# A change to a kernel

A Trainium2 kernel in Tile for eight cores. Each change is traced through the code before it is run; then its result is given, and at the end why.

## The inputs

From the reference program:

~~~python
kernel_name = 'mk_macaron_d2_jaxref_r4_4a4f8f'
~~~

The reference program's inputs, by name, type and shape, before any split over the cores:

~~~text
L0_attn_x: bfloat16 [8, 512, 256]
L0_attn_Wq: bfloat16 [256, 256]
L0_attn_bq: bfloat16 [256]
L0_attn_Wk: bfloat16 [256, 256]
L0_attn_bk: bfloat16 [256]
L0_attn_Wv: bfloat16 [256, 256]
L0_attn_bv: bfloat16 [256]
L0_attn_Wo: bfloat16 [256, 256]
L0_attn_bo: bfloat16 [256]
L0_attn_gamma: bfloat16 [256]
L0_attn_beta: bfloat16 [256]
L0_ffn_w_freq_real: bfloat16 [256, 256]
L0_ffn_w_freq_imag: bfloat16 [256, 256]
L0_ffn_bias: bfloat16 [256]
L1_attn_w_in: bfloat16 [256, 1024]
L1_attn_conv_w: bfloat16 [512, 1, 4]
L1_attn_conv_b: bfloat16 [512]
L1_attn_w_xproj: bfloat16 [512, 32]
L1_attn_w_dt: bfloat16 [512, 512]
L1_attn_b_dt: bfloat16 [512]
L1_attn_A_log: bfloat16 [512, 16]
L1_attn_D: bfloat16 [512]
L1_attn_w_out: bfloat16 [512, 256]
L1_attn_ln_g: bfloat16 [256]
L1_attn_ln_b: bfloat16 [256]
L1_ffn_gate_w: bfloat16 [8, 256]
L1_ffn_gate_b: bfloat16 [8]
L1_ffn_w0: bfloat16 [8, 512, 256]
L1_ffn_b0: bfloat16 [8, 512]
L1_ffn_w1: bfloat16 [8, 512, 256]
L1_ffn_b1: bfloat16 [8, 512]
L1_ffn_w2: bfloat16 [8, 256, 512]
L1_ffn_b2: bfloat16 [8, 256]
~~~

## The kernel

This version passes the check below.

~~~python
import numpy as np
import ml_dtypes
from concourse import mybir
import concourse.bass as bass
f32 = mybir.dt.float32
bf = mybir.dt.bfloat16
hf = mybir.dt.float16
f32r = mybir.dt.float32r
i32 = mybir.dt.int32
AF = mybir.ActivationFunctionType
ALU = mybir.AluOpType
AX = mybir.AxisListType
ET = mybir.EngineType
NT = 4
TPC = 2
NCH = NT // TPC
TN = TPC * 128
BUFS = {"big8": 4, "s4": 6, "H": 3, "CH": 3, "act": 2, "sil": 3,
        "xr0": 3, "xr1": 3, "tf0": 3, "tf1": 3, "xn0": 1, "xn1": 1, "xT0": 1, "xT1": 1, "wT0": 1, "wT1": 1,
        "xb0": 1, "xb1": 1, "zs0": 1, "zs1": 1, "ub0": 1, "ub1": 1, "ut0": 1, "ut1": 1, "dt0": 1, "dt1": 1,
        "fin0": 1, "fin1": 1}
def input_shard_spec():
    return {"L0_attn_x": (("core_a", "core_b", "hbm"), None, None)}
def _consts():
    n = np.arange(256)
    ang = 2.0 * np.pi * ((n[:, None] * n[None, :]) % 256) / 256.0
    C, S = np.cos(ang), np.sin(ang)
    t = lambda m: m.reshape(2, 128, 256).transpose(1, 0, 2).reshape(128, 512)
    bones = np.zeros((128, 4))
    for j in range(4):
        bones[32 * j:32 * j + 32, j] = 1.0
    cb = np.concatenate([np.eye(128), bones, np.zeros((128, 4))], axis=1).astype(ml_dtypes.bfloat16)
    pos = np.arange(512, dtype=np.float32)[:, None]
    div = np.exp(np.arange(0, 256, 2, dtype=np.float32) * np.float32(-np.log(10000.0) / 256))
    pe = np.zeros((512, 256), np.float32)
    pe[:, 0::2] = np.sin(pos * div)
    pe[:, 1::2] = np.cos(pos * div)
    pe = pe.reshape(4, 128, 256).transpose(1, 0, 2).reshape(128, 1024)
    kaug = np.zeros((128, 4), np.float32)
    kaug[0::32, :] = 1.0
    cs = np.concatenate([t(C), t(S)], axis=1).astype(np.float32)
    pk = np.concatenate([pe, kaug], axis=1).astype(np.float32)
    return np.ascontiguousarray(cb), np.ascontiguousarray(cs), np.ascontiguousarray(pk)
def kernel(tc, ins, outs):
    nc = tc.nc
    V, S, G, T = nc.vector, nc.scalar, nc.gpsimd, nc.tensor
    out = outs[0]
    with (
        tc.tile_pool(name="const", bufs=1) as cp,
        tc.tile_pool(name="work", bufs=2) as wp,
        tc.tile_pool(name="psum", bufs=3, space=bass.MemoryType.PSUM) as pp,
    ):
        _n = [0]
        _any = [0]
        def ps(shape, dt=f32, c=0):
            _n[0] += 1
            if c is None:
                _any[0] += 1
                c = 0 if _any[0] % 3 == 0 else 1
            return pp.tile(shape, dt, name="ps%d" % _n[0], tag="ps%d" % c, bufs=4 if c else 2)
        def pacc(shape, dt=f32, c=0):
            _n[0] += 1
            return pp.tile(shape, dt, name="pacc%d" % _n[0], tag="acc%d" % (c % 2), bufs=1)
        def ct(shape, dt, name):
            return cp.tile(shape, dt, name=name)
        def wt(shape, dt, tag, bufs=None):
            _n[0] += 1
            bufs = BUFS.get(tag, bufs)
            if bufs is None:
                return wp.tile(shape, dt, name="%s_%d" % (tag, _n[0]), tag=tag)
            return wp.tile(shape, dt, name="%s_%d" % (tag, _n[0]), tag=tag, bufs=bufs)
        cb_np, cs_np, pk_np = _consts()
        cb_d = nc.inline_tensor(cb_np, name="cbtab")
        cs_d = nc.inline_tensor(cs_np, name="cstab")
        pk_d = nc.inline_tensor(pk_np, name="pktab")
        kp = lambda nme: ins[nme].rearrange("(k p) n -> p k n", p=128)
        warm = ct([128, 1], f32, "warm")
        V.memset(warm[:], 0.0)
        S.activation(warm[:], warm[:], AF.Exp)
        xin = wt([128, 4, 256], bf, "H")
        nc.sync.dma_start(out=xin[:], in_=ins["L0_attn_x"][0].rearrange("(c p) d -> p c d", p=128))
        cs = wt([128, 2, 2, 256], f32r, "s4")
        nc.gpsimd.dma_start(out=cs[:], in_=cs_d[:, :].rearrange("p (t k n) -> p t k n", t=2, k=2))
        wrib = wt([128, 2, 2, 256], bf, "act")
        nc.sync.dma_start(out=wrib[:, 0], in_=kp("L0_ffn_w_freq_real"))
        nc.scalar.dma_start(out=wrib[:, 1], in_=kp("L0_ffn_w_freq_imag"))
        cb = ct([128, 136], bf, "cb")
        nc.sync.dma_start(out=cb[:], in_=cb_d[:, :])
        ident = cb[:, 0:128]
        bones = cb[:, 128:132]
        pe = wt([128, 4, 256], f32, "s4")
        nc.scalar.dma_start(out=pe[:], in_=pk_d[:, 0:1024].rearrange("p (c d) -> p c d", c=4))
        kaug_t = ct([128, 4], f32, "kaug")
        nc.sync.dma_start(out=kaug_t[:], in_=pk_d[:, 1024:1028])
        kaug = kaug_t[:]
        vr = ct([96, 128], bf, "vr")
        V.memset(vr[:], 0.0)
        wqk = wt([128, 2, 2, 256], bf, "act")
        wv = wt([128, 2, 256], bf, "zs0")
        wo = wt([128, 2, 256], bf, "zs1")
        rb = ct([128, 4, 256], bf, "rb")
        pb_ = lambda nme: ins[nme][:].partition_broadcast(128)
        nc.gpsimd.dma_start(out=wqk[:, 0], in_=kp("L0_attn_Wq"))
        nc.gpsimd.dma_start(out=wqk[:, 1], in_=kp("L0_attn_Wk"))
        nc.gpsimd.dma_start(out=rb[:, 0], in_=pb_("L0_ffn_bias"))
        for r, nme in ((82, "L0_attn_bq"), (86, "L0_attn_bk")):
            nc.gpsimd.dma_start(out=vr[r:r + 4].rearrange("g (j i) -> g j i", j=4)[:, :, 1:17],
                                in_=ins[nme].rearrange("(g j i) -> g j i", j=4, i=16))
        cpart = lambda nme: ins[nme].rearrange("(c p) -> c p", p=128)
        nc.sync.dma_start(out=vr[0:32], in_=ins["L1_ffn_b0"].rearrange("e (c p) -> (e c) p", p=128))
        nc.sync.dma_start(out=vr[32:64], in_=ins["L1_ffn_b1"].rearrange("e (c p) -> (e c) p", p=128))
        nc.sync.dma_start(out=vr[80:82], in_=cpart("L0_attn_bv"))
        for r, n_, nme in ((64, 4, "L1_attn_conv_b"), (68, 4, "L1_attn_b_dt"), (72, 4, "L1_attn_D"),
                           (76, 2, "L1_attn_ln_g"), (78, 2, "L1_attn_ln_b")):
            nc.sync.dma_start(out=vr[r:r + n_], in_=cpart(nme))
        nc.gpsimd.dma_start(out=wv[:], in_=kp("L0_attn_Wv"))
        va = wt([128, 4, 16, 32], hf, "dt0")
        G.memset(va[:], 0.0)
        G.memset(va[:, :, :, 16:17], 1.0)
        wqp = wt([128, 2, 2, 4, 4, 32], bf, "s4")
        G.memset(wqp[:], 0.0)
        nc.gpsimd.dma_start(out=wo[:], in_=kp("L0_attn_Wo"))
        nc.gpsimd.dma_start(out=rb[:, 1], in_=pb_("L0_attn_gamma"))
        nc.gpsimd.dma_start(out=rb[:, 2], in_=pb_("L0_attn_beta"))
        nc.gpsimd.dma_start(out=rb[:, 3], in_=pb_("L0_attn_bo"))
        for i in range(2):
            for k in range(2):
                lastq = G.tensor_copy(wqp[:, i, k, :, :, 1:17],
                                      wqk[:, i, k].rearrange("p (g j i) -> p g j i", g=4, j=4))
        with tc.issue_after(lastq.ins):
            gbb = ct([128, 8], bf, "gbb")
            nc.gpsimd.dma_start(out=gbb[:], in_=pb_("L1_ffn_gate_b"))
            gw = ct([8, 256], bf, "gw")
            nc.gpsimd.dma_start(out=gw[:], in_=ins["L1_ffn_gate_w"][:, :])
            b2 = ct([8, 256], bf, "b2")
            nc.gpsimd.dma_start(out=b2[:], in_=ins["L1_ffn_b2"][:, :])
            win = wt([128, 2, 512], bf, "H")
            nc.gpsimd.dma_start(out=win[:], in_=ins["L1_attn_w_in"][:, 0:512].rearrange("(k p) n -> p k n", p=128))
            wz = ct([128, 2, 512], bf, "wz")
            nc.gpsimd.dma_start(out=wz[:], in_=ins["L1_attn_w_in"][:, 512:1024].rearrange("(k p) n -> p k n", p=128))
            cwb = wt([128, 2048], bf, "s4")
            nc.gpsimd.dma_start(out=cwb[:], in_=ins["L1_attn_conv_w"].rearrange("c o k -> (c o k)").partition_broadcast(128))
            wxp = ct([128, 4, 32], bf, "wxp")
            nc.gpsimd.dma_start(out=wxp[:], in_=kp("L1_attn_w_xproj"))
            wdt = ct([128, 4, 512], bf, "wdt")
            nc.gpsimd.dma_start(out=wdt[:], in_=kp("L1_attn_w_dt"))
            alog = ct([128, 4, 16], bf, "alog")
            nc.gpsimd.dma_start(out=alog[:], in_=kp("L1_attn_A_log"))
            wout = ct([128, 4, 256], bf, "wout")
            nc.gpsimd.dma_start(out=wout[:], in_=kp("L1_attn_w_out"))
        w0t, w1t, w2t = [], [], []
        for e in range(8):
            a = ct([128, 2, 512], bf, "w0t%d" % e)
            b = ct([128, 2, 512], bf, "w1t%d" % e)
            c = ct([128, 4, 256], bf, "w2t%d" % e)
            nc.sync.dma_start_transpose(out=a[:], in_=ins["L1_ffn_w0"][e])
            nc.sync.dma_start_transpose(out=b[:], in_=ins["L1_ffn_w1"][e])
            nc.sync.dma_start_transpose(out=c[:], in_=ins["L1_ffn_w2"][e])
            w0t.append(a)
            w1t.append(b)
            w2t.append(c)
        def rsqrt(v, n, tag, E):
            y = wt([128, n], f32, tag + "y")
            a = wt([128, n], f32, tag + "a")
            E.tensor_scalar(y[:].bitcast(i32), v[:].bitcast(i32), -0.5, 1597463007.0, ALU.mult, ALU.add)
            for _ in range(2):
                if E is V:
                    V.scalar_tensor_tensor(a[:], v[:], -0.5, y[:], ALU.mult, ALU.mult)
                    V.tensor_tensor(a[:], a[:], y[:], ALU.mult)
                    V.scalar_tensor_tensor(y[:], a[:], 1.5, y[:], ALU.add, ALU.mult)
                else:
                    E.tensor_tensor(a[:], v[:], y[:], ALU.mult)
                    E.tensor_tensor(a[:], a[:], y[:], ALU.mult)
                    E.tensor_scalar(a[:], a[:], -0.5, 1.5, ALU.mult, ALU.add)
                    E.tensor_tensor(y[:], a[:], y[:], ALU.mult)
            return y
        def stats(aps, tag, E=None, double=False):
            E = E or V
            n = len(aps)
            st = wt([128, n, 6], f32, tag + "st")
            mv = wt([128, n, 2], f32, tag + "mv")
            for i, ap in enumerate(aps):
                V.bn_stats(st[:, i, :], ap)
            for i, ap in enumerate(aps):
                V.bn_aggr(mv[:, i, :], st[:, i, :])
            m = 2 * n if double else n
            v = wt([128, m], f32, tag + "v%d" % m)
            E.tensor_scalar(v[:, 0:n], mv[:, :, 1], 1e-5, None, ALU.add)
            if double:
                E.tensor_scalar(v[:, n:m], mv[:, :, 1], 1.0 + 1e-5, 1e-10, ALU.mult, ALU.add)
            r = rsqrt(v, m, tag + "m%d" % m, E)
            return mv, r
        def transposed(xn, c, evac=None):
            p = ps([128, 2, TN], hf, c)
            for i in range(TPC):
                for k in range(2):
                    T.transpose(p[:, k, i * 128:(i + 1) * 128], xn[:, i, k * 128:(k + 1) * 128], identh[:])
            if evac is not None:
                evac(p)
                return None
            xt = wt([128, 2, TN], hf, "xT%d" % c)
            S.activation(xt[:], p[:], AF.Copy)
            return xt
        mv0, r0 = stats([xin[:, i, :] for i in range(4)], "f4")
        wri = wt([128, 3, 2, 256], f32r, "big8")
        V.tensor_copy(wri[:, 0], wrib[:, 0])
        V.tensor_copy(wri[:, 1], wrib[:, 1])
        V.tensor_scalar(wri[:, 2], wrib[:, 1], -1.0, None, ALU.mult)
        Cm, Sm = cs[:, 0], cs[:, 1]
        identf = ct([128, 128], f32, "identf")
        identh = ct([128, 128], hf, "identh")
        V.tensor_copy(identh[:], ident)
        V.tensor_copy(identf[:], ident)
        pq = wt([128, 2, 2, 256], f32r, "s4")
        for which in range(2):
            p = ps([128, 2, 256], c=which)
            terms = ((0, Cm), (1, Sm)) if which == 0 else ((0, Sm), (2, Cm))
            for m in range(2):
                n = 0
                for t, rh in terms:
                    for kc in range(2):
                        T.matmul(p[:, m], wri[:, t, kc, m * 128:(m + 1) * 128], rh[:, kc], start=(n == 0), stop=(n == 3))
                        n += 1
            if which == 0:
                V.tensor_copy(pq[:, which], p[:])
            else:
                S.activation(pq[:, which], p[:], AF.Copy)
        p = ps([128, 2, 256])
        for m in range(2):
            n = 0
            for t, rh in ((0, Cm), (1, Sm)):
                for kc in range(2):
                    T.matmul(p[:, m], pq[:, t, kc, m * 128:(m + 1) * 128], rh[:, kc], start=(n == 0), stop=(n == 3))
                    n += 1
        M = ct([128, 2, 256], f32r, "M")
        S.activation(M[:], p[:], AF.Copy, scale=0.5 / 256.0)
        V.tensor_scalar(rb[:, 0], rb[:, 0], 0.5, None, ALU.mult)
        def ffn(c, src, dst, st=None, E=None):
            mv, r = st if st is not None else stats([src[:, i, :] for i in range(TPC)], "f%d" % c, E)
            o_ = c * TPC if st is not None else 0
            xn = wt([128, TPC, 256], f32, "tf%d" % c)
            for i in range(TPC):
                V.tensor_scalar(xn[:, i, :], src[:, i, :], mv[:, o_ + i, 0:1], r[:, o_ + i:o_ + i + 1], ALU.subtract, ALU.mult)
            xb_ = wt([128, TPC, 256], f32, "tf%d" % c)
            for i in range(TPC):
                (G if E is G else V).tensor_tensor(xb_[:, i, :], src[:, i, :], rb[:, 0], ALU.add)
            pT = ps([128, 2, TN], c=c)
            for i in range(TPC):
                for k in range(2):
                    T.transpose(pT[:, k, i * 128:(i + 1) * 128], xn[:, i, k * 128:(k + 1) * 128], identf[:])
            xt = wt([128, 2, TN], f32r, "tf%d" % c)
            S.activation(xt[:], pT[:], AF.Copy)
            p = ps([128, TPC, 256], c=c)
            for i in range(TPC):
                for k in range(2):
                    T.matmul(p[:, i], xt[:, k, i * 128:(i + 1) * 128], M[:, k], start=(k == 0), stop=(k == 1))
            V.tensor_tensor(dst[:], p[:], xb_[:], ALU.add)
        X1 = [wt([128, TPC, 256], f32, "xr%d" % c) for c in range(NCH)]
        for c in range(NCH):
            ffn(c, xin[:, c * TPC:(c + 1) * TPC, :], X1[c], st=(mv0, r0))
        pv = ps([128, 96], bf)
        T.transpose(pv[:], vr[:], ident[0:96, 0:96])
        cols = ct([128, 96], f32, "cols")
        V.tensor_copy(cols[:], pv[:])
        V.tensor_tensor(cols[:, 86:90], cols[:, 86:90], kaug, ALU.add)
        b0c, b1c = cols[:, 0:32], cols[:, 32:64]
        cvb, bdt, Dc = cols[:, 64:68], cols[:, 68:72], cols[:, 72:76]
        lng, lnb, bqc, bkc = cols[:, 76:78], cols[:, 78:80], cols[:, 82:86], cols[:, 86:90]
        qk = wt([128, 2, 4, 512], hf, "big8")
        qT, kT = qk[:, 0], qk[:, 1]
        hT = wt([128, 2, 512], hf, "H")
        mv1, r1 = stats([X1[i // TPC][:, i % TPC, :] for i in range(4)], "f4")
        hs = []
        for c in range(NCH):
            h = wt([128, TPC, 256], f32, "tf%d" % c)
            for i in range(TPC):
                V.tensor_scalar(h[:, i, :], X1[c][:, i, :], mv1[:, c * TPC + i, 0:1], r1[:, c * TPC + i:c * TPC + i + 1], ALU.subtract, ALU.mult)
            hb16 = wt([128, TPC, 256], hf, "xn%d" % c)
            V.tensor_tensor(hb16[:], h[:], pe[:, c * TPC:(c + 1) * TPC, :], ALU.add)
            hs.append(h)
            def ev(p, c=c):
                S.activation(hT[:, :, c * TN:(c + 1) * TN], p[:], AF.Copy)
            transposed(hb16, c, evac=ev)
        def qk_proj(g):
            for i, (dst, bc) in enumerate(((qT, bqc), (kT, bkc))):
                p = ps([128, 512], c=1)
                for k in range(2):
                    T.matmul(p[:], wqp[:, i, k, g].rearrange("p j i -> p (j i)"), hT[:, k, :], start=(k == 0), stop=(k == 1))
                V.tensor_scalar(dst[:, g], p[:], bc[:, g:g + 1], None, ALU.add)
        def v_proj():
            for t in range(4):
                p = ps([128, 256], c=1)
                for k in range(2):
                    T.matmul(p[:], hT[:, k, t * 128:(t + 1) * 128], wv[:, k], start=(k == 0), stop=(k == 1))
                V.tensor_copy(va[:, t, :, 0:16], p[:].rearrange("p (h i) -> p h i", h=16))
        last_exp = [None]
        last_nsq = [None]
        def attn_group(c, o, g, pc):
            E = wt([128, 4, 4, TN], bf, "big8")
            n = 512 // TN
            for j0 in (0, 2):
                for th in range(4 // n):
                    pp2 = [ps([128, n, TN], c=None) for jj in range(2)]
                    for q_ in range(n):
                        t = th * n + q_
                        for jj in range(2):
                            j = j0 + jj
                            T.matmul(pp2[jj][:, q_], kT[32 * j:32 * j + 32, g, t * 128:(t + 1) * 128],
                                     qT[32 * j:32 * j + 32, g, c * TN:(c + 1) * TN], start=True, stop=True,
                                     tile_position=(32 * j, 0))
                    for jj in range(2):
                        last_exp[0] = S.activation(E[:, j0 + jj, th * n:(th + 1) * n, :], pp2[jj][:], AF.Exp, scale=0.25)
            def av():
                po = pacc([128, TN], c=0)
                for t in range(4):
                    for j in range(4):
                        T.matmul(po[32 * j:32 * j + 32, :], va[:, t, g * 4 + j, :], E[:, j, t, :],
                                 start=(t == 0), stop=(t == 3), tile_position=(0, 32 * j))
                ou = wt([128, TN], f32, "sil")
                V.tensor_copy(ou[:], po[:])
                pt_ = pacc([128, TPC, 4, 32], c=1)
                for i in range(TPC):
                    T.transpose(pt_[:, i].rearrange("p j d -> p (j d)"), ou[:, i * 128:(i + 1) * 128], identf[:])
                rc = wt([128, TPC, 4, 1], f32, "rc%d" % c)
                V.reciprocal(rc[:], pt_[:, :, :, 16:17])
                V.tensor_tensor(o[:, :, g * 64:(g + 1) * 64].rearrange("p i (j d) -> p i j d", j=4),
                                pt_[:, :, :, 0:16], rc[:].to_broadcast([128, TPC, 4, 16]), ALU.mult)
            return av
        def attn_core(c, o, pc):
            prev = None
            for g in range(4):
                nxt = attn_group(c, o, g, pc)
                if prev is not None:
                    prev()
                prev = nxt
            prev()
        nmx = wt([128, 2, 16], bf, "nmx", bufs=1)
        def check_group(g):
            nsq = wt([128, 2, 512], bf, "H")
            V.tensor_tensor(nsq[:, 0], qT[:, g], qT[:, g], ALU.mult)
            last_nsq[0] = V.tensor_tensor(nsq[:, 1], kT[:, g], kT[:, g], ALU.mult)
            pn = ps([128, 4, 2, 4], c=1)
            for t in range(4):
                for i in range(2):
                    T.matmul(pn[:, t, i], nsq[:, i, t * 128:(t + 1) * 128], bones, start=True, stop=True)
            V.tensor_reduce(nmx[:, :, g * 4:(g + 1) * 4], pn[:].rearrange("p t i h -> p i h t"), axis=AX.X, op=ALU.max)
        def check_flag():
            pt = ps([16, 2, 128], bf, c=1)
            for i in range(2):
                T.transpose(pt[:, i], nmx[:, i], ident)
            n2 = wt([16, 2], f32, "n2", bufs=1)
            V.tensor_reduce(n2[:], pt[:], axis=AX.X, op=ALU.max)
            bad = wt([16, 1], bf, "bad", bufs=1)
            V.tensor_scalar(bad[:], n2[:, 0:1], n2[:, 1:2], 40000.0 * 0.96, ALU.mult, ALU.is_gt)
            ones16 = wt([16, 1], bf, "ones16", bufs=1)
            G.memset(ones16[:], 1.0)
            pb = ps([1, 1], c=1)
            T.matmul(pb[:], bad[:], ones16[:], start=True, stop=True)
            flag = wt([1, 1], i32, "flag", bufs=1)
            V.tensor_copy(flag[:], pb[:])
            return flag
        oo = [wt([128, TPC, 256], hf, "xn%d" % c) for c in range(NCH)]
        qk_proj(0)
        v_proj()
        qk_proj(1)
        prev = None
        for c in range(NCH):
            for g in range(4):
                nxt = attn_group(c, oo[c], g, 0)
                if c == 0:
                    if g < 2:
                        qk_proj(g + 2)
                    check_group(g)
                if prev is not None:
                    prev()
                prev = nxt
                if c == 1 and g == 0:
                    flag = check_flag()
        prev()
        bvb = wt([128, 2, 128], hf, "sil")
        for k in range(2):
            V.tensor_copy(bvb[:, k], cols[:, 80 + k:81 + k].to_broadcast([128, 128]))
        p = ps([128, 256], c=1)
        for k in range(2):
            T.matmul(p[:], bvb[:, k], wo[:, k], start=(k == 0), stop=(k == 1))
        cvec = ct([128, 256], f32, "cvec")
        V.tensor_tensor(cvec[:], p[:], rb[:, 3], ALU.add)
        hpc = []
        for c in range(NCH):
            hc_ = wt([128, TPC, 256], f32, "xr%d" % c)
            V.tensor_tensor(hc_[:], hs[c][:], pe[:, c * TPC:(c + 1) * TPC, :], ALU.add)
            for i in range(TPC):
                V.tensor_tensor(hc_[:, i, :], hc_[:, i, :], cvec[:], ALU.add)
            for i in range(TPC):
                V.tensor_tensor(X1[c][:, i, :], X1[c][:, i, :], rb[:, 2], ALU.add)
            hpc.append(hc_)
        p = ps([128, 2, 8], bf, c=1)
        for k in range(2):
            T.transpose(p[:, k], gw[:, k * 128:(k + 1) * 128], ident[0:8, 0:8])
        gwt = ct([128, 2, 8], bf, "gwt")
        V.tensor_copy(gwt[:], p[:])
        prev()
        rv = nc.values_load(flag[0:1, 0:1], engines=(ET.PE, ET.DVE, ET.Activation), min_val=0, max_val=16)
        with tc.If(rv > 0):
            nm = wt([128, 4, 4, 4, 32], hf, "s4")
            V.memset(nm[:], 0.0)
            for g in range(4):
                for s_ in range(4):
                    for j in range(4):
                        p = ps([128, 512], c=1)
                        T.matmul(p[:], qT[32 * j:32 * j + 32, g, s_ * 128:(s_ + 1) * 128], kT[32 * j:32 * j + 32, g, :],
                                 start=True, stop=True, tile_position=(32 * j, 0))
                        mx = wt([128, 1], f32, "mx")
                        V.reduce_max(mx[:], p[:], axis=AX.X)
                        V.tensor_scalar(nm[:, s_, g, j, 0:1], mx[:], -1.0, None, ALU.mult)
            for s_ in range(4):
                for g in range(4):
                    p = ps([128, 128], hf, c=1)
                    T.transpose(p[:], nm[:, s_, g].rearrange("p j i -> p (j i)"), identh[:])
                    V.tensor_tensor(qT[:, g, s_ * 128:(s_ + 1) * 128], qT[:, g, s_ * 128:(s_ + 1) * 128], p[:], ALU.add)
            for c in range(NCH):
                attn_core(c, oo[c], 0)
        def late_setup():
            wik = ct([128, 2, 4, 512], hf, "wik")
            cwv = cwb[:].rearrange("p (c k) -> p k c", k=4)
            for k in range(2):
                for tap in range(4):
                    G.tensor_tensor(wik[:, k, tap], win[:, k, 0:512], cwv[:, tap], ALU.mult)
            Aneg = ct([128, 4, 16], f32, "Aneg")
            S.activation(Aneg[:], alog[:], AF.Exp)
            G.tensor_scalar(Aneg[:], Aneg[:], -1.0, None, ALU.mult)
            dD = ct([128, 4, 128], hf, "dD")
            for k in range(4):
                G.tensor_scalar(dD[:, k], ident, Dc[:, k:k + 1], None, ALU.mult)
            return wik, Aneg, dD
        def attn_post(c, o):
            oT = transposed(o, c)
            p = ps([128, TPC, 256], c=c)
            for i in range(TPC):
                for k in range(2):
                    T.matmul(p[:, i], oT[:, k, i * 128:(i + 1) * 128], wo[:, k], start=(k == 0), stop=(k == 1))
            y = wt([128, TPC, 256], f32, "tf%d" % c)
            V.tensor_tensor(y[:], p[:], hpc[c][:], ALU.add)
            mv, r = stats([y[:, i, :] for i in range(TPC)], "f%d" % c, V)
            x2 = wt([128, TPC, 256], f32, "xr%d" % c)
            for i in range(TPC):
                V.scalar_tensor_tensor(y[:, i, :], y[:, i, :], mv[:, i, 0:1], rb[:, 1], ALU.subtract, ALU.mult)
                V.scalar_tensor_tensor(x2[:, i, :], y[:, i, :], r[:, i:i + 1], X1[c][:, i, :], ALU.mult, ALU.add)
            return x2
        def expert(c, xt, e, alt, onpool=False):
            act = wt([128, 4, TN], hf, "act")
            for hc in range(4):
                p01 = ps([128, 2, TN], c=None if alt else c)
                for q_, ww in ((0, w1t), (1, w0t)):
                    for k in range(2):
                        T.matmul(p01[:, q_], ww[e][:, k, hc * 128:(hc + 1) * 128], xt[:, k], start=(k == 0), stop=(k == 1))
                sil = wt([128, TN], f32, "sil")
                ix = e * 4 + hc
                S.activation(sil[:], p01[:, 0], AF.Silu, bias=b1c[:, ix:ix + 1])
                if onpool:
                    h0b = wt([128, TN], f32, "h0b", bufs=2)
                    S.activation(h0b[:], p01[:, 1], AF.Identity, bias=b0c[:, ix:ix + 1])
                    G.tensor_tensor(act[:, hc], h0b[:], sil[:], ALU.mult)
                else:
                    V.scalar_tensor_tensor(act[:, hc], p01[:, 1], b0c[:, ix:ix + 1], sil[:], ALU.add, ALU.mult)
            def out(dst, w):
                po = pacc([128, TPC, 256], c=c + (e if alt else 0))
                for i in range(TPC):
                    for hc in range(4):
                        T.matmul(po[:, i], act[:, hc, i * 128:(i + 1) * 128], w2t[e][:, hc], start=(hc == 0), stop=(hc == 3))
                for i in range(TPC):
                    V.scalar_tensor_tensor(dst[:, i, :], po[:, i], w[:, i, e:e + 1], dst[:, i, :], ALU.mult, ALU.add)
            return out
        def moe(c, src, dst, alt=8, E=None, gate_exp=False, pool=()):
            mv, r = stats([src[:, i, :] for i in range(TPC)], "f%d" % c, E)
            xn = wt([128, TPC, 256], f32, "tf%d" % c)
            for i in range(TPC):
                V.tensor_scalar(xn[:, i, :], src[:, i, :], mv[:, i, 0:1], r[:, i:i + 1], ALU.subtract, ALU.mult)
            pT = ps([128, 2, TN], c=c)
            for i in range(TPC):
                for k in range(2):
                    T.transpose(pT[:, k, i * 128:(i + 1) * 128], xn[:, i, k * 128:(k + 1) * 128], identf[:])
            xt = wt([128, 2, TN], hf, "xT%d" % c)
            S.activation(xt[:], pT[:], AF.Copy)
            xlo = wt([128, 2, TN], hf, "xn%d" % c)
            V.tensor_tensor(xlo[:], pT[:], xt[:], ALU.subtract)
            yield
            pg = ps([128, TPC, 8], c=c)
            for i in range(TPC):
                n = 0
                for xx in (xt, xlo):
                    for k in range(2):
                        T.matmul(pg[:, i], xx[:, k, i * 128:(i + 1) * 128], gwt[:, k], start=(n == 0), stop=(n == 3))
                        n += 1
            L = wt([128, TPC, 8], f32, "L%d" % c)
            V.tensor_tensor(L[:], pg[:], gbb[:, None, :].to_broadcast([128, TPC, 8]), ALU.add)
            mx = wt([128, TPC, 8], f32, "mx8%d" % c)
            for i in range(TPC):
                V.max(mx[:, i, :], L[:, i, :])
            dm = wt([128, TPC, 1], f32, "dm%d" % c)
            V.tensor_tensor(dm[:], mx[:, :, 0:1], mx[:, :, 1:2], ALU.subtract)
            th = wt([128, TPC, 1], f32, "th%d" % c)
            w12 = wt([128, TPC, 2], f32, "w12%d" % c)
            if gate_exp:
                S.activation(th[:], dm[:], AF.Exp, scale=-1.0)
                V.tensor_scalar(th[:], th[:], 2.0, 2.0, ALU.mult, ALU.add)
                V.reciprocal(w12[:, :, 0:1], th[:])
                V.tensor_scalar(w12[:, :, 1:2], w12[:, :, 0:1], -1.0, 0.5, ALU.mult, ALU.add)
            else:
                S.activation(th[:], dm[:], AF.Tanh, scale=0.5)
                V.tensor_scalar(w12[:, :, 0:1], th[:], 0.25, 0.25, ALU.mult, ALU.add)
                V.tensor_scalar(w12[:, :, 1:2], th[:], -0.25, 0.25, ALU.mult, ALU.add)
            w = wt([128, TPC, 8], f32, "w%d" % c)
            wb = wt([128, TPC, 8], hf, "wb%d" % c)
            w2_ = wt([128, TPC, 8], f32, "w2_%d" % c)
            for i in range(TPC):
                V.tensor_scalar(w[:, i], L[:, i], mx[:, i, 0:1], w12[:, i, 0:1], ALU.is_equal, ALU.mult)
                V.tensor_scalar(w2_[:, i], L[:, i], mx[:, i, 1:2], w12[:, i, 1:2], ALU.is_equal, ALU.mult)
            V.tensor_tensor(w[:], w[:], w2_[:], ALU.add)
            V.tensor_copy(wb[:], w[:])
            pw = ps([8, TN], hf, c)
            for i in range(TPC):
                T.transpose(pw[:, i * 128:(i + 1) * 128], wb[:, i], identh[:])
            wT = wt([8, TN], hf, "wT%d" % c)
            V.tensor_copy(wT[:], pw[:])
            p = ps([128, TPC, 256], c=c)
            for i in range(TPC):
                T.matmul(p[:, i], wT[:, i * 128:(i + 1) * 128], b2[:], start=True, stop=True)
            V.tensor_tensor(dst[:], p[:], src[:], ALU.add)
            yield
            rest = expert(c, xt, 0, alt <= 0, 0 in pool)
            for e in range(1, 8):
                nxt = expert(c, xt, e, alt <= e, e in pool)
                rest(dst, w)
                rest = nxt
                yield
            rest(dst, w)
            yield
        xnT = ct([128, 2, 3 + 512], hf, "xnT")
        G.memset(xnT[:, :, 0:3], 0.0)
        hprev = [None] * 4
        bcd = [nc.dram_tensor("bcd%d" % c, [16, TN], hf) for c in range(NCH)]
        def mamba(c, src, dst):
            s0 = c * TN
            mv, r = stats([src[:, i, :] for i in range(TPC)], "f%d" % c, G, double=True)
            xn = wt([128, TPC, 256], hf, "xn%d" % c)
            xu = wt([128, TPC, 256], f32, "tf%d" % c)
            for i in range(TPC):
                V.tensor_scalar(xn[:, i, :], src[:, i, :], mv[:, i, 0:1], r[:, TPC + i:TPC + i + 1], ALU.subtract, ALU.mult)
                V.tensor_scalar(xu[:, i, :], src[:, i, :], mv[:, i, 0:1], r[:, i:i + 1], ALU.subtract, ALU.mult)
            G.tensor_tensor(xu[:], xu[:], src[:], ALU.add)
            def ev(p):
                for k in range(2):
                    V.tensor_scalar(xnT[:, k, 3 + s0:3 + s0 + TN], p[:, k], lng[:, k:k + 1], lnb[:, k:k + 1], ALU.mult, ALU.add)
            transposed(xn, c, evac=ev)
            yield
            xbT = wt([128, 4, TN], hf, "xb%d" % c)
            zs = wt([128, 4, TN], hf, "zs%d" % c)
            for dc in range(4):
                p = ps([128, TN], c=c)
                n = 0
                for k in range(2):
                    for tap in range(4):
                        T.matmul(p[:], wik[:, k, tap, dc * 128:(dc + 1) * 128], xnT[:, k, s0 + tap:s0 + tap + TN],
                                 start=(n == 0), stop=(n == 7))
                        n += 1
                S.activation(xbT[:, dc], p[:], AF.Silu, bias=cvb[:, dc:dc + 1])
                p = ps([128, TN], c=c)
                for k in range(2):
                    T.matmul(p[:], wz[:, k, dc * 128:(dc + 1) * 128], xnT[:, k, 3 + s0:3 + s0 + TN],
                             start=(k == 0), stop=(k == 1))
                S.activation(zs[:, dc], p[:], AF.Silu)
            pc = ps([16, TN], c=c)
            for dc in range(4):
                T.matmul(pc[:], wxp[:, dc, 16:32], xbT[:, dc], start=(dc == 0), stop=(dc == 3))
            csb = wt([16, TN], hf, "csb%d" % c, bufs=1)
            V.tensor_copy(csb[:], pc[:])
            nc.sync.dma_start(out=bcd[c][:, :], in_=csb[:])
            Cb = wt([128, 16, TN], hf, "big8")
            nc.sync.dma_start(out=Cb[:].rearrange("p n t -> p (n t)"),
                              in_=bcd[c][:, :].rearrange("n t -> (n t)").partition_broadcast(128))
            dB = wt([128, TPC, 16, 128], hf, "big8")
            pB = ps([128, TPC, 16], c=c)
            for i in range(TPC):
                for dc in range(4):
                    T.matmul(pB[:, i], xbT[:, dc, i * 128:(i + 1) * 128], wxp[:, dc, 0:16], start=(dc == 0), stop=(dc == 3))
            Bt = wt([128, TPC, 16], f32, "Bt%d" % c, bufs=1)
            V.tensor_copy(Bt[:], pB[:])
            for i in range(TPC):
                G.affine_select(out=dB[:, i], in_=Bt[:, i, :, None].to_broadcast([128, 16, 128]),
                                pattern=[[0, 16], [-1, 128]], compare_op=ALU.is_equal, fill=0.0, base=0, channel_multiplier=1)
            ab = wt([128, 4, TN], f32, "s4")
            dt = wt([128, 4, TN], f32, "dt%d" % c)
            for dc in range(4):
                p = ps([128, TN], c=c)
                for k in range(4):
                    T.matmul(p[:], wdt[:, k, dc * 128:(dc + 1) * 128], xbT[:, k], start=(k == 0), stop=(k == 3))
                S.activation(ab[:, dc], p[:], AF.Abs, bias=bdt[:, dc:dc + 1])
                V.tensor_scalar(dt[:, dc], p[:], bdt[:, dc:dc + 1], 0.0, ALU.add, ALU.max)
            yield
            S.activation(ab[:], ab[:], AF.Exp, scale=-1.0)
            S.activation(ab[:], ab[:], AF.Ln, bias=1.0)
            V.tensor_tensor(dt[:], dt[:], ab[:], ALU.add)
            ub = wt([128, 4, TN], hf, "ub%d" % c)
            V.tensor_tensor(ub[:], dt[:], xbT[:], ALU.mult)
            ut = wt([128, TPC, 512], hf, "ut%d" % c)
            for i in range(TPC):
                p = ps([128, 512], hf, c)
                for dc in range(4):
                    T.transpose(p[:, dc * 128:(dc + 1) * 128], ub[:, dc, i * 128:(i + 1) * 128], identh[:])
                V.tensor_copy(ut[:, i], p[:])
            yield
            yz = wt([128, 4, TN], hf, "ub%d" % c)
            nb = 512 // TN
            for dc in range(4):
                py = pacc([128, TN], c=c + dc)
                T.matmul(py[:], dD[:, dc], xbT[:, dc], start=True, stop=False)
                hp = wt([128, 16], f32, "hp%d" % dc) if c + 1 < NCH else None
                for n4 in range(0, 16, 4):
                    dA = wt([128, 4, TN], f32, "s4")
                    H = wt([128, 4, TN], hf, "H")
                    for n in range(4):
                        S.activation(dA[:, n], dt[:, dc], AF.Exp, scale=Aneg[:, dc, n4 + n:n4 + n + 1])
                    for m0 in range(0, 4, nb):
                        n0 = n4 + m0
                        p = ps([128, nb, TN], c=c)
                        for i in range(TPC):
                            T.matmul(p[:, :, i * 128:(i + 1) * 128], ut[:, i, dc * 128:(dc + 1) * 128], dB[:, i, n0:n0 + nb, :],
                                     start=True, stop=True)
                        for b_ in range(nb):
                            m = m0 + b_
                            init = 0.0 if c == 0 else hprev[dc][:, n4 + m:n4 + m + 1]
                            V.tensor_tensor_scan(H[:, m], dA[:, m], p[:, b_], init, ALU.mult, ALU.add)
                        CH = wt([128, nb, TN], hf, "CH")
                        G.tensor_tensor(CH[:], H[:, m0:m0 + nb], Cb[:, n0:n0 + nb], ALU.mult)
                        for b_ in range(nb):
                            T.matmul(py[:], identh[:], CH[:, b_], start=False, stop=(n0 + b_ == 15))
                    if hp is not None:
                        V.tensor_copy(hp[:, n4:n4 + 4], H[:, :, TN - 1])
                    if n4 == 0 and dc > 0:
                        V.tensor_tensor(yz[:, pend[0]], pend[1][:], zs[:, pend[0]], ALU.mult)
                    if n4 < 12:
                        yield
                if hp is not None:
                    hprev[dc] = hp
                pend = (dc, py)
                yield
            V.tensor_tensor(yz[:, pend[0]], pend[1][:], zs[:, pend[0]], ALU.mult)
            p = ps([128, TPC, 256], c=c)
            for i in range(TPC):
                for dc in range(4):
                    T.matmul(p[:, i], yz[:, dc, i * 128:(i + 1) * 128], wout[:, dc], start=(dc == 0), stop=(dc == 3))
            V.tensor_tensor(dst[:], p[:], xu[:], ALU.add)
        def run(g, n=10 ** 6):
            for _ in range(n):
                if next(g, 0) == 0:
                    return
        def braid(ga, na, gb, nb_):
            live = [ga, gb]
            while any(live):
                for k, n in ((0, na), (1, nb_)):
                    for _ in range(n):
                        if live[k] is not None and next(live[k], 0) == 0:
                            live[k] = None
        def xr(c):
            return wt([128, TPC, 256], f32, "xr%d" % c)
        mybufs = [nc.dram_tensor("mine%d" % c, [128, 512], bf) for c in range(0)]
        def send(c, x6):
            fin = wt([128, TPC, 256], bf, "xn%d" % c)
            V.tensor_copy(fin[:], x6[:])
            every = wt([128, 8, TPC * 256], bf, "big8")
            with tc.collective(replica_groups=[list(range(8))], shared_outs=[every[:]], sems=1) as cc:
                (recv,) = cc.sems
                cc.remote_dma_broadcast_einops(every[:], fin[:].rearrange("p i d -> p (i d)"), remote_sem=recv, repeat="R p f -> S p R f")
                cc.wait_inc(recv, 16, acquire=[every[:]])
            eng = (nc.sync, nc.scalar)
            for i in range(TPC):
                t0 = (c * TPC + i) * 128
                eng[i].dma_start(out=out[:, t0:t0 + 128, :].rearrange("r p d -> p r d"),
                                 in_=every[:, :, i * 256:(i + 1) * 256])
        x3, x4, m1 = [None, None], [None, None], [None, None]
        for c in range(NCH):
            x2 = attn_post(c, oo[c])
            x3[c] = xr(c)
            ffn(c, x2, x3[c], E=V)
            x4[c] = xr(c)
            m1[c] = moe(c, x3[c], x4[c], gate_exp=True, alt=0 if c == 0 else 8)
            run(m1[c], 2)
        m10, m11 = m1
        wik, Aneg, dD = late_setup()
        run(m10)
        x5 = [xr(0), None]
        s0_ = mamba(0, x4[0], x5[0])
        with tc.manual_schedule(engines={ET.Activation}):
            run(m11, 1)
            run(s0_, 2)
            run(m11, 3)
            run(s0_, 1)
            run(m11)
            x5[1] = xr(1)
            s1_ = mamba(1, x4[1], x5[1])
            run(s1_, 1)
            run(s0_, 5)
            run(s1_, 2)
            run(s0_)
            x6 = [xr(0), None]
            run(s1_, 8)
            m20 = moe(0, x5[0], x6[0], gate_exp=True, alt=0)
            run(m20, 2)
            run(s1_)
            run(m20, 3)
            x6[1] = xr(1)
            m21 = moe(1, x5[1], x6[1], alt=0)
            run(m21, 2)
            run(m20)
            run(m21, 2)
        send(0, x6[0])
        run(m21)
        send(1, x6[1])
~~~

## The check

Each version is built for the chip and then run in the instruction-level simulator with its race detector on. The run must end, and the outputs must be finite and agree with the reference within bounds. A version can fail by a data race, a semaphore race, a deadlock, NaN or inf, wrong values, a read of memory that it has not written, or a refusal by the build. The simulator fills memory that was never written with NaN and refuses most reads of bytes that still belong to an earlier tile. Tile gives a tile its slot at its first write; tiles of one tag take their slots in the order in which the code first writes them, while other ready work may be reordered; a deadlock over slots is found when the kernel is built.

## Change 1, to the kernel above

~~~diff
--- before.py
+++ after.py
@@ -15,8 +15,8 @@
 TPC = 2
 NCH = NT // TPC
 TN = TPC * 128
-BUFS = {"big8": 4, "s4": 6, "H": 3, "CH": 3, "act": 2, "sil": 3,
-        "xr0": 3, "xr1": 3, "tf0": 3, "tf1": 3, "xn0": 1, "xn1": 1, "xT0": 1, "xT1": 1, "wT0": 1, "wT1": 1,
+BUFS = {"big8": 4, "s4": 5, "H": 3, "CH": 3, "act": 2, "sil": 3,
+        "xr0": 3, "xr1": 3, "tf0": 2, "tf1": 2, "xn0": 1, "xn1": 1, "xT0": 1, "xT1": 1, "wT0": 1, "wT1": 1,
         "xb0": 1, "xb1": 1, "zs0": 1, "zs1": 1, "ub0": 1, "ub1": 1, "ut0": 1, "ut1": 1, "dt0": 1, "dt1": 1,
         "fin0": 1, "fin1": 1}
 def input_shard_spec():
@@ -300,7 +300,7 @@
             n = 512 // TN
             for j0 in (0, 2):
                 for th in range(4 // n):
-                    pp2 = [ps([128, n, TN], c=None) for jj in range(2)]
+                    pp2 = [ps([128, n, TN], c=None if pc == 0 else 1) for jj in range(2)]
                     for q_ in range(n):
                         t = th * n + q_
                         for jj in range(2):
@@ -311,7 +311,7 @@
                     for jj in range(2):
                         last_exp[0] = S.activation(E[:, j0 + jj, th * n:(th + 1) * n, :], pp2[jj][:], AF.Exp, scale=0.25)
             def av():
-                po = pacc([128, TN], c=0)
+                po = pacc([128, TN], c=pc)
                 for t in range(4):
                     for j in range(4):
                         T.matmul(po[32 * j:32 * j + 32, :], va[:, t, g * 4 + j, :], E[:, j, t, :],
@@ -333,7 +333,9 @@
                 if prev is not None:
                     prev()
                 prev = nxt
+                yield
             prev()
+            yield
         nmx = wt([128, 2, 16], bf, "nmx", bufs=1)
         def check_group(g):
             nsq = wt([128, 2, 512], bf, "H")
@@ -364,22 +366,19 @@
         v_proj()
         qk_proj(1)
         prev = None
-        for c in range(NCH):
-            for g in range(4):
-                nxt = attn_group(c, oo[c], g, 0)
-                if c == 0:
-                    if g < 2:
-                        qk_proj(g + 2)
-                    check_group(g)
-                if prev is not None:
-                    prev()
-                prev = nxt
-                if c == 1 and g == 0:
-                    flag = check_flag()
+        for g in range(4):
+            nxt = attn_group(0, oo[0], g, 0)
+            if g < 2:
+                qk_proj(g + 2)
+            check_group(g)
+            if prev is not None:
+                prev()
+            prev = nxt
+        flag = check_flag()
         prev()
         bvb = wt([128, 2, 128], hf, "sil")
         for k in range(2):
-            V.tensor_copy(bvb[:, k], cols[:, 80 + k:81 + k].to_broadcast([128, 128]))
+            G.tensor_copy(bvb[:, k], cols[:, 80 + k:81 + k].to_broadcast([128, 128]))
         p = ps([128, 256], c=1)
         for k in range(2):
             T.matmul(p[:], bvb[:, k], wo[:, k], start=(k == 0), stop=(k == 1))
@@ -388,11 +387,9 @@
         hpc = []
         for c in range(NCH):
             hc_ = wt([128, TPC, 256], f32, "xr%d" % c)
-            V.tensor_tensor(hc_[:], hs[c][:], pe[:, c * TPC:(c + 1) * TPC, :], ALU.add)
-            for i in range(TPC):
-                V.tensor_tensor(hc_[:, i, :], hc_[:, i, :], cvec[:], ALU.add)
-            for i in range(TPC):
-                V.tensor_tensor(X1[c][:, i, :], X1[c][:, i, :], rb[:, 2], ALU.add)
+            G.tensor_tensor(hc_[:], hs[c][:], pe[:, c * TPC:(c + 1) * TPC, :], ALU.add)
+            G.tensor_tensor(hc_[:], hc_[:], cvec[:, None, :].to_broadcast([128, TPC, 256]), ALU.add)
+            G.tensor_tensor(X1[c][:], X1[c][:], rb[:, 2:3, :].to_broadcast([128, TPC, 256]), ALU.add)
             hpc.append(hc_)
         p = ps([128, 2, 8], bf, c=1)
         for k in range(2):
@@ -418,8 +415,8 @@
                     p = ps([128, 128], hf, c=1)
                     T.transpose(p[:], nm[:, s_, g].rearrange("p j i -> p (j i)"), identh[:])
                     V.tensor_tensor(qT[:, g, s_ * 128:(s_ + 1) * 128], qT[:, g, s_ * 128:(s_ + 1) * 128], p[:], ALU.add)
-            for c in range(NCH):
-                attn_core(c, oo[c], 0)
+            for _ in attn_core(0, oo[0], 0):
+                pass
         def late_setup():
             wik = ct([128, 2, 4, 512], hf, "wik")
             cwv = cwb[:].rearrange("p (c k) -> p k c", k=4)
@@ -447,29 +444,26 @@
                 V.scalar_tensor_tensor(y[:, i, :], y[:, i, :], mv[:, i, 0:1], rb[:, 1], ALU.subtract, ALU.mult)
                 V.scalar_tensor_tensor(x2[:, i, :], y[:, i, :], r[:, i:i + 1], X1[c][:, i, :], ALU.mult, ALU.add)
             return x2
-        def expert(c, xt, e, alt, onpool=False):
+        def expert(c, xt, e, wbc, po, alt):
             act = wt([128, 4, TN], hf, "act")
-            for hc in range(4):
-                p01 = ps([128, 2, TN], c=None if alt else c)
-                for q_, ww in ((0, w1t), (1, w0t)):
-                    for k in range(2):
-                        T.matmul(p01[:, q_], ww[e][:, k, hc * 128:(hc + 1) * 128], xt[:, k], start=(k == 0), stop=(k == 1))
-                sil = wt([128, TN], f32, "sil")
-                ix = e * 4 + hc
-                S.activation(sil[:], p01[:, 0], AF.Silu, bias=b1c[:, ix:ix + 1])
-                if onpool:
-                    h0b = wt([128, TN], f32, "h0b", bufs=2)
-                    S.activation(h0b[:], p01[:, 1], AF.Identity, bias=b0c[:, ix:ix + 1])
-                    G.tensor_tensor(act[:, hc], h0b[:], sil[:], ALU.mult)
-                else:
-                    V.scalar_tensor_tensor(act[:, hc], p01[:, 1], b0c[:, ix:ix + 1], sil[:], ALU.add, ALU.mult)
-            def out(dst, w):
-                po = pacc([128, TPC, 256], c=c + (e if alt else 0))
+            for h2 in range(2):
+                sil = wt([128, 2, TN], hf, "sil")
+                p01s = []
+                for q in range(2):
+                    hc = h2 * 2 + q
+                    p01 = ps([128, 2, TN], c=None if alt else c)
+                    for q_, ww in ((0, w1t), (1, w0t)):
+                        for k in range(2):
+                            T.matmul(p01[:, q_], ww[e][:, k, hc * 128:(hc + 1) * 128], xt[:, k], start=(k == 0), stop=(k == 1))
+                    ix = e * 4 + hc
+                    S.activation(sil[:, q], p01[:, 0], AF.Silu, bias=b1c[:, ix:ix + 1])
+                    G.tensor_tensor(sil[:, q], sil[:, q], wbc[:, e], ALU.mult)
+                    V.scalar_tensor_tensor(act[:, hc], p01[:, 1], b0c[:, ix:ix + 1], sil[:, q], ALU.add, ALU.mult)
+            def out():
                 for i in range(TPC):
                     for hc in range(4):
-                        T.matmul(po[:, i], act[:, hc, i * 128:(i + 1) * 128], w2t[e][:, hc], start=(hc == 0), stop=(hc == 3))
-                for i in range(TPC):
-                    V.scalar_tensor_tensor(dst[:, i, :], po[:, i], w[:, i, e:e + 1], dst[:, i, :], ALU.mult, ALU.add)
+                        T.matmul(po[:, i], act[:, hc, i * 128:(i + 1) * 128], w2t[e][:, hc], start=False,
+                                 stop=(e == 7 and hc == 3))
             return out
         def moe(c, src, dst, alt=8, E=None, gate_exp=False, pool=()):
             mv, r = stats([src[:, i, :] for i in range(TPC)], "f%d" % c, E)
@@ -510,31 +504,37 @@
                 S.activation(th[:], dm[:], AF.Tanh, scale=0.5)
                 V.tensor_scalar(w12[:, :, 0:1], th[:], 0.25, 0.25, ALU.mult, ALU.add)
                 V.tensor_scalar(w12[:, :, 1:2], th[:], -0.25, 0.25, ALU.mult, ALU.add)
-            w = wt([128, TPC, 8], f32, "w%d" % c)
             wb = wt([128, TPC, 8], hf, "wb%d" % c)
             w2_ = wt([128, TPC, 8], f32, "w2_%d" % c)
             for i in range(TPC):
+                V.tensor_scalar(w2_[:, i], L[:, i], mx[:, i, 1:2], w12[:, i, 1:2], ALU.is_equal, ALU.mult)
+            w = wt([128, TPC, 8], f32, "w%d" % c)
+            for i in range(TPC):
                 V.tensor_scalar(w[:, i], L[:, i], mx[:, i, 0:1], w12[:, i, 0:1], ALU.is_equal, ALU.mult)
-                V.tensor_scalar(w2_[:, i], L[:, i], mx[:, i, 1:2], w12[:, i, 1:2], ALU.is_equal, ALU.mult)
-            V.tensor_tensor(w[:], w[:], w2_[:], ALU.add)
-            V.tensor_copy(wb[:], w[:])
+            V.tensor_tensor(wb[:], w[:], w2_[:], ALU.add)
             pw = ps([8, TN], hf, c)
             for i in range(TPC):
                 T.transpose(pw[:, i * 128:(i + 1) * 128], wb[:, i], identh[:])
             wT = wt([8, TN], hf, "wT%d" % c)
             V.tensor_copy(wT[:], pw[:])
-            p = ps([128, TPC, 256], c=c)
-            for i in range(TPC):
-                T.matmul(p[:, i], wT[:, i * 128:(i + 1) * 128], b2[:], start=True, stop=True)
-            V.tensor_tensor(dst[:], p[:], src[:], ALU.add)
-            yield
-            rest = expert(c, xt, 0, alt <= 0, 0 in pool)
+            wbc = wt([128, 8, TN], hf, "wbc%d" % c, bufs=1)
+            for e in range(0, 8, 2):
+                p = ps([128, 2, TN], c=c)
+                for q in range(2):
+                    T.matmul(p[:, q], identh[0:8, e + q:e + q + 1].to_broadcast([8, 128]), wT[:], start=True, stop=True)
+                S.activation(wbc[:, e:e + 2], p[:], AF.Copy)
+            po = pacc([128, TPC, 256], c=c)
+            for i in range(TPC):
+                T.matmul(po[:, i], wT[:, i * 128:(i + 1) * 128], b2[:], start=True, stop=False)
+            yield
+            rest = expert(c, xt, 0, wbc, po, alt <= 0)
             for e in range(1, 8):
-                nxt = expert(c, xt, e, alt <= e, e in pool)
-                rest(dst, w)
+                nxt = expert(c, xt, e, wbc, po, alt <= e)
+                rest()
                 rest = nxt
                 yield
-            rest(dst, w)
+            rest()
+            V.tensor_tensor(dst[:], po[:], src[:], ALU.add)
             yield
         xnT = ct([128, 2, 3 + 512], hf, "xnT")
         G.memset(xnT[:, :, 0:3], 0.0)
@@ -679,15 +679,34 @@
                 eng[i].dma_start(out=out[:, t0:t0 + 128, :].rearrange("r p d -> p r d"),
                                  in_=every[:, :, i * 256:(i + 1) * 256])
         x3, x4, m1 = [None, None], [None, None], [None, None]
-        for c in range(NCH):
+        def chain(c):
             x2 = attn_post(c, oo[c])
             x3[c] = xr(c)
+            yield
             ffn(c, x2, x3[c], E=V)
+            yield
             x4[c] = xr(c)
-            m1[c] = moe(c, x3[c], x4[c], gate_exp=True, alt=0 if c == 0 else 8)
-            run(m1[c], 2)
-        m10, m11 = m1
-        wik, Aneg, dD = late_setup()
+            m1[c] = moe(c, x3[c], x4[c], E=V, gate_exp=True, alt=0 if c == 0 else 8)
+            run(m1[c], 1)
+            yield
+            run(m1[c], 1)
+            yield
+        a1, c0 = attn_core(1, oo[1], 1), chain(0)
+        run(a1, 2)
+        run(c0, 2)
+        run(a1, 1)
+        run(c0, 1)
+        run(a1)
+        run(c0)
+        m10 = m1[0]
+        with tc.issue_after(last_exp[0].ins):
+            run(m10, 2)
+            wik, Aneg, dD = late_setup()
+        c1 = chain(1)
+        run(c1, 2)
+        run(m10, 2)
+        run(c1)
+        m11 = m1[1]
         run(m10)
         x5 = [xr(0), None]
         s0_ = mamba(0, x4[0], x5[0])
~~~

### Trace

1. Hunks in order.
 - `BUFS`: `s4` 6→5, `tf0`/`tf1` 3→2.
 - `attn_group`: `ps` class and `po` bank now chosen by `pc`. `attn_core` becomes a generator.
 - Head loop covers only c=0; `check_flag` follows it.
 - `bvb`, `hc_` and `X1` updates move to GpSimd, with broadcast operands.
 - The If block redoes only chunk 0.
 - `expert`: gate weight folded into `sil` (now [128,2,256] fp16); output accumulates into a shared `po`, `start=False`.
 - `moe`: new `wbc0`/`wbc1` tiles, stationary broadcast of an `identh` column, one `po = pacc(..., c=c)` per moe, opened by the `b2` matmul and read once at the end.
 - Tail: `chain(c)` generators, the first interleaved with `attn_core(1, oo[1], 1)`.

2. Space. `s4` drops one 4 KiB slot, each `tf` one 2 KiB slot, and `wbc` adds 2 × 4 KiB. The net is zero. `sil` stays at 1 KiB.

3. Are two `tf` slots enough? In `ffn`, `xn` and `xb_` fill both, and `xt` needs `xn` released. `xn`'s last readers are the transposes into `pT`, and `xt` reads `pT`, so the slot frees first. `hs[c]` dies at `hc_`. `xu` in mamba holds one slot, and nothing else of that chunk needs two before it ends. For `s4`: `cs`, `pe`, `wqp`, `cwb`, `pq` make five, and later tiles follow the release of `cs`/`pq`. No cycle there.

4. GpSimd operands: `cols`, `hs`, `pe`, `cvec`, `rb`, `X1`, `sil` and `wbc` are all in SBUF, so the PSUM ban is respected. `identh[0:8, ...]` with step 0 is a K=8 fp16 stationary against `wT` [8,256] fp16; partitions agree.

5. Does chunk 1 read the adjusted `qT` when the If runs? The If rewrites `qT` for all four `s_`, and `a1` is traced after it, so `oo[1]` is computed from whichever `qT` stands. The second `prev()` repeats group 3 of chunk 0 into the same `oo[0]` bytes, with `E` still live. Harmless.

6. Banks in the first interleave. With `pc=1`, `po` and `pt_` both use `acc1` (bufs=1): `po` is copied to `ou` before `pt_` is written. `run(c0)` opens moe 0's `po` in `acc0`. `run(c1)` opens moe 1's in `acc1`, after `a1`. `run(m10)` ends, then `run(m11)` ends before `s0_` reaches its `py` (it has consumed only three yields: transposed, dt, ut). This part flows.

7. Bits inside `po`. `po` is [128,2,256] fp32 = 2048 bytes, exactly one bank. The loop `T.matmul(po[:, i], wT..., b2[:], start=True, stop=False)` runs for i=0 and then i=1. The Trainium skill's PSUM page says a first-flag matmul clears the written-bits of the whole 2 KiB bank on its quadrants. So i=1 clears i=0's bits while that group is open. Expert 0's first `start=False` matmul on `po[:, 0]` therefore overwrites the `b2` term instead of adding. Row tile i=0 of each moe loses its bias. On the chip the value would be finite and wrong.

8. Now the second round, where `po` is held long. `s1_` yields: one, then two more, then `run(s1_, 8)`. Each `dc` yields at n4=0, 4, 8 and once at its end, which is four, so eight covers dc=0 (`acc1`, since c+dc=1) and dc=1 (`acc0`). dc=1's `py` is read only at dc=2, n4=0.

9. `run(m20, 2)` goes to the second yield, past `po = pacc(..., c=0)` and its `b2` matmuls, so m20's `po` is next in `acc0` after dc=1's `py`. That `py` reader is traced later but does not depend on `po`, so this alone can resolve by reordering.

10. `run(s1_)` then traces dc=2 (`acc1`, 3%2) and dc=3: `py = pacc([128, TN], c=c + dc)` with 1+3=4, which is `acc0`. With bufs=1, dc=3's first matmul waits for m20's `po` to be released. Its last reader is `V.tensor_tensor(dst[:], po[:], src[:], ALU.add)` after expert 7. That is reached only in the final `run(m20)`, after `run(m20, 3)` has traced experts 1 to 3.

11. Can m20 finish without s1? Between them stands `m21 = moe(1, x5[1], x6[1], alt=0)` with `run(m21, 2)`. Its `pT = ps(..., c=1)` transposes need normalised `x5[1]`, written by s1's last line after all four `yz` slices, including dc=3's `py`. Remaining m20 experts use `c=None` (alt=0), so two of every three `p01` are `ps1` tiles, traced after m21's `pT` in tag `ps1`. Tiles of a tag are first written in code order, so these wait for `pT`.

12. The same closes on ACT: the region is under `tc.manual_schedule(engines={ET.Activation})`, so m21's `S.activation(xt[:], pT[:], AF.Copy)` stands before experts 4–7's Silu. The `ps1` order suffices even without that.

13. Could the passing shape have had this? There `po` belonged to one expert and was read just after its matmuls, so `acc0` was free for dc=3. The long hold is new. Cycle: dc=3 `py` → m20 `po` release → m20 later experts → m21 `pT` → `x5[1]` → dc=3 `py`.

14. Weighing. The cycle does not depend on timing and is met while slots are allocated at build. The fault of step 7 is also certain, but needs a program that is built. The forecast is a slot deadlock over `acc0`, found first at the build, with the fault of step 7 hidden behind it.

Verdict before the run: it deadlocks (chance of passing: 3 in 100).

### Result

The version deadlocked.

~~~text
concourse.bass_interp.DeadlockException: Deadlock detected!
Tile pacc874_3779 (needed by I-3780, InstMatmult from kernel.py::617) is waiting for a slot of tag 'acc0' of pool 'psum' (bufs=1); all of that tag's slots are held by pacc848_3677.
Tile CH_886_3826 (needed by I-3827, InstTensorTensor from kernel.py::635) is waiting for a slot of tag 'CH' of pool 'work' (bufs=3); all of that tag's slots are held by CH_878_3792, CH_880_3801, CH_884_3817.
Tile ps968_4207 (needed by I-4208, InstMatmult from kernel.py::457) is waiting for a slot of tag 'ps0' of pool 'psum' (bufs=2); all of that tag's slots are held by ps958_4147, ps964_4182.
If the tiles on a line above must be live at the same time, raise bufs= for their tag or give some of them another tag.
Core 0, ins I-3794, InstMatmult from kernel.py::637 deadlocked waiting for instruction I-3780, InstMatmult from kernel.py::617 to start in instruction I-3794
Core 0, ins I-3795, InstMatmult from kernel.py::637 deadlocked waiting for instruction I-3794, InstMatmult from kernel.py::637 to start in instruction I-3795
Core 0, ins I-3803, InstMatmult from kernel.py::637 deadlocked waiting for instruction I-3795, InstMatmult from kernel.py::637 to start in instruction I-3803
Core 0, ins I-3828, InstMatmult from kernel.py::637 deadlocked waiting for instruction I-3827, InstTensorTensor from kernel.py::635 to complete in instruction I-3828
Core 0, ins I-3829, InstMatmult from kernel.py::637 deadlocked waiting for instruction I-3827, InstTensorTensor from kernel.py::635 to complete in instruction I-3829
Core 0, ins I-3829, InstMatmult from kernel.py::637 deadlocked waiting for instruction I-3828, InstMatmult from 
~~~

## Trying a fix

Steps 8 to 13: `pacc874_3779`, needed by I-3780, is chunk 1's dc=3 `py`; `pacc848_3677` holds `acc0` as m20's `po`. That `po` must open after `s1_` ends. Step 7's hidden loss needs one first-flag per bank. The `CH` and `ps0` waits likely follow.

~~~diff
--- before.py
+++ after.py
@@ -526,5 +526,5 @@
             po = pacc([128, TPC, 256], c=c)
             for i in range(TPC):
-                T.matmul(po[:, i], wT[:, i * 128:(i + 1) * 128], b2[:], start=True, stop=False)
+                T.matmul(po[:, i], wT[:, i * 128:(i + 1) * 128], b2[:], start=(i == 0), stop=False)
             yield
             rest = expert(c, xt, 0, wbc, po, alt <= 0)
@@ -726,7 +726,7 @@
             run(s1_, 8)
             m20 = moe(0, x5[0], x6[0], gate_exp=True, alt=0)
-            run(m20, 2)
+            run(m20, 1)
             run(s1_)
-            run(m20, 3)
+            run(m20, 4)
             x6[1] = xr(1)
             m21 = moe(1, x5[1], x6[1], alt=0)
~~~

m20's first stage opens no accumulator, so both remaining `py` tiles are traced and read before its `po` takes `acc0`; m21 then takes `acc1`. Five m20 stages are still run before m21. With one first-flag, i=1 finds clear bits and overwrites, leaving i=0's bias in place. No space is added. The remaining risks are an unseen slot hold in the tail and fp16 rounding of the gated activations; both look small. Chance of passing: 83 in 100.

The patched version stopped with an error in the simulator.

~~~text
concourse.bass_interp.WorkerFailure: Worker process crashed during simulation: 1 (exit code 1), 2 (exit code 1), 3 (exit code 1), 4 (exit code 1), 5 (exit code 1), 6 (exit code 1), 7 (exit code 1), 8 (exit code 1)
Worker 1 raised RuntimeError: I-2288: start=False matmul into pacc434_1770 outside an open accumulation group in that PSUM bank (none started, already stopped, or the data belongs to another group): missing start=True?
(The other workers' errors are in this exception's `raised`, and on stderr.)
~~~

### A second try, on top of the first

The build passed, so the slot deadlock is gone; the first patch fell short on the group's end. The message names `pacc434_1770`, whose first write should be I-1771, the `b2` matmul of a moe's `po`, likely m10's. I-2288 is numbered 517 higher, so the i=1 `b2` matmul is not the refused one. It likely belongs to expert 7, the only expert with a stop: `stop=(e == 7 and hc == 3)` holds first at i=0, after which four `start=False` matmuls for i=1 enter the same bank. Of the listed reasons "already stopped" fits. With one start for the bank, there must be one stop, on its last matmul: i == TPC - 1, hc == 3, e == 7. Both moe calls per chunk share this line; other shared banks give every group its own start.

~~~diff
--- before.py
+++ after.py
@@ -464,5 +464,5 @@
                     for hc in range(4):
                         T.matmul(po[:, i], act[:, hc, i * 128:(i + 1) * 128], w2t[e][:, hc], start=False,
-                                 stop=(e == 7 and hc == 3))
+                                 stop=(e == 7 and hc == 3 and i == TPC - 1))
             return out
         def moe(c, src, dst, alt=8, E=None, gate_exp=False, pool=()):
~~~

Each `po` now has one start at the i=0 bias and one stop at the 66th matmul: 2 for `b2` plus 64 for eight experts. No matmul follows the stop, and the final add reads afterwards. The group's state appears to belong to the bank, since one stop closed both halves. The risk is that the i=0 half still counts as open when read, or that the fp16 gated path exceeds the bounds; neither looks likely. Chance of passing: 84 in 100.

The patched version passed the check.

The slot fix is confirmed by the build that followed it, and the one stop by the pass; no run tested `start=(i == 0)` alone, and the patched version was not run on a chip. The patch cures the deadlock but orders more than needed: m20's whole gate stage, not only its `po`, is now traced behind the rest of `s1_`. The change is otherwise kept. The second cause placed I-2288 by likelihood; only its stop line was then edited.

## Why change 1 failed

The deciding rule is given with the check: tiles of one tag are first written in code order, here with `bufs=1`. `run(m20, 2)` put m20's `po` ahead of dc=3's `py` in `acc0`, and its release needed experts that stood behind that `py`. Before the change, each expert's `po` was opened in `out(dst, w)` and read at once, so the same `py` line was safe.

The hidden fault has two halves. `po`'s bank may be given no second start here because, as step 7 says, a second one clears the first half's written-bits. One stop is needed because the simulator treats the group as closed for the whole bank after the first: the pass differs from the refused version only in that line. The Trainium skill's PSUM page reports no observable effect of the last-matmul flag on hardware, so the stop half rests on the simulator's rule, while the start half concerns the chip. The second try taken alone therefore only meets that rule of the simulator; the cure of the deadlock and the single start are in the first try. Before the change each half of `po` ran its own group from start to stop, with no return to the other half.

The trace in hindsight. The forecast was right. Step 10 decided it, with steps 11 and 12 closing the cycle. Step 10 has one false count: "`run(m20, 3)` has traced experts 1 to 3". `rest = expert(c, xt, 0, ...)` follows the second `yield`, so experts 0 to 3 are traced; the cycle is unchanged. The result also settles step 9: m20's `po` did obtain the slot after dc=1's `py`. Step 7 named a second fault, the `start=True` on i=1 clearing i=0's bits; no run showed it, since the first version had no program and the patched version no longer has that start. The trace did not mention the early stop at i=0, which the first try's run brought out. The deadlock itself rested on printed lines.

To carry over. When an accumulator in a `bufs=1` tag is changed to live across generator yields, list every later tile of that tag traced before its last reader, and check whether that reader depends, through another tag's order or a manually ordered engine, on one of them. If its halves are different columns of one PSUM bank on the same partitions and are returned to in turn, give the bank one start, on its first matmul, and, for the simulator, one stop, on its last.
